# A change to a kernel

A Trainium2 kernel in raw Bass. Each change is traced through the code before it is run; then its result is given, and at the end why.

## The kernel

This version passes the check below. Parts that the changes do not touch are left out, as marked.

~~~python
from contextlib import ExitStack
import numpy as np
import concourse.bass as bass
from concourse import mybir
F32 = mybir.dt.float32
F32R = mybir.dt.float32r
F16 = mybir.dt.float16
I32 = mybir.dt.int32
ALU = mybir.AluOpType
ACT = mybir.ActivationFunctionType
AX = mybir.AxisListType
P = 128
C = 64
B, HH, WW = 4, 16, 16
N = HH * WW
T = B * N
NB = T // P
HALF = 512
BIG = 1.0e30
class Chain:
    def __init__(self, sem):
        self.sem, self.n, self.base = sem, 0, 0
    def __call__(self, eng, ins):
        ins.then_inc(self.sem, 1)
        self.n += 1
        eng.wait_ge(self.sem, self.n + self.base)
    def go_on(self, ins):
        ins.then_inc(self.sem, 1)
# ... lines 29 to 31 left out
class Shared:
    def __init__(self, nc, ctx):
        self.nc, self.ctx, self.sems, self.norms, self.backs, self.pads = nc, ctx, {}, 0, 0, 0
        self.dve_step = Chain(self.sem("dve_step"))
        self.act_step = Chain(self.sem("act_step"))
        sb = lambda name, shape: ctx.enter_context(nc.sbuf_tensor(name, shape, F32))
        self.X = sb("X", [P, NB, C])
# ... lines 39 to 42 left out
        self.XT = sb("XT", [C + 1, T])
        self.Y = sb("Y", [C, T])
        self.Y2 = sb("Y2", [P, HALF])
        self.ident = sb("ident", [P, P])
        self.PS = ctx.enter_context(nc.psum_tensor("PS", [P, 8, HALF], F32))
    def sem(self, name):
        if name not in self.sems:
# ... lines 50 to 56 stand in the diff
def over(ap, shape):
    return ap.unsqueeze(2).broadcast_to(shape)
def norm_vector(v, m, eps):
    k = m.norms + 1
    do = lambda ins: m.dve_step(v, ins)
    var, dev, rdev = (m.stat[:, j, :] for j in range(1, 4))
    full = [P, NB, C]
    for j in range(NB):
        m.dve_step.go_on(v.bn_stats(m.moments[:, j, 0:6], m.X[:, j, :]))
    v.wait_ge(m.dve_step.sem, m.dve_step.n)
    for j in range(NB):
        m.dve_step.go_on(v.bn_aggr(m.moments[:, j, 6:8], m.moments[:, j, 0:6]))
    v.wait_ge(m.dve_step.sem, m.dve_step.n)
    v.tensor_scalar(var.unsqueeze(2), m.moments[:, :, 7:8], eps, None, ALU.add).then_inc(m.sem("norm_var"), 1)
# ... lines 71 to 73 left out
    v.tensor_tensor(m.Xn[:], m.Xn[:], over(rdev, full), ALU.mult).then_inc(m.sem("norm_out"), 1)
    v.wait_ge(m.sem("norm_out"), k)
def norm_scalar(a, m, padded=None):
# ... lines 77 to 79 left out
    for h in range(2):
        a.wait_ge(m.sem("norm_turned"), 2 * (k - 1) + h + 1)
        a.copy(m.XT[0:C, h * HALF:(h + 1) * HALF], m.PS[0:C, h, :]).then_inc(m.sem("norm_xt"), 1)
    if padded is not None:
        a.wait_ge(m.sem("padded_zero"), m.pads + 1)
        for low in range(2):
# ... lines 86 to 92 left out
        last = t.transpose(m.PS[0:C, j // 4, (j % 4) * P:(j % 4 + 1) * P], m.Xn[:, j, :], m.ident[:])
# ... lines 94 to 96 left out
def back_tensor(t, m, stacked=False):
    t.wait_ge(m.sem("y_ready"), m.backs + 1)
    if stacked:
        for j in range(NB // 2):
            last = t.transpose(m.PS[:, 7, j * P:(j + 1) * P], m.Y2[:, j * P:(j + 1) * P], m.ident[:])
    else:
        for j in range(NB):
            last = t.transpose(m.PS[:, 7, j * C:(j + 1) * C], m.Y[:, j * P:(j + 1) * P], m.ident[0:C, 0:C])
    last.then_inc(m.sem("y_turned"), 1)
# ... lines 106 to 110 left out
def back_vector(v, m, stacked=False):
    y, view = turned_result(m, stacked)
    v.wait_ge(m.sem("y_turned"), m.backs + 1)
    m.dve_step(v, v.tensor_tensor(view(m.X), view(m.X), y, ALU.add))
def batch_stats_vector(v, m, rows, src, stats, agg, eps, gamma, beta, scale, shift, tag):
    do = lambda ins: m.dve_step(v, ins)
# ... lines 117 to 129 left out
def softmax_vector(v, m, p, rows, blocks, mx, tag, k):
    do = lambda ins: m.dve_step(v, ins)
    shape = [rows, blocks, 8]
    do(v.tensor_reduce(mx, p, AX.X, ALU.max))
    v.tensor_tensor(p, p, over(mx, shape), ALU.subtract).then_inc(m.sem(tag + "_less_max"), 1)
    v.wait_ge(m.sem(tag + "_exp"), k)
    do(v.tensor_reduce(mx, p, AX.X, ALU.add))
    do(v.reciprocal(mx, mx))
    do(v.tensor_tensor(p, p, over(mx, shape), ALU.mult))
# ... lines 139 to 141 left out
SENTINEL = -1.0e30
def top_mask_vector(v, m, p16, top8, marked, blocks, choices, keep, wide):
    do = lambda ins: m.dve_step(v, ins)
# ... lines 145 to 148 left out
    for b in range(blocks):
        do(v.match_replace(out=marked[:, b, 0:wide + 8 - keep], in_to_replace=top8[:, b, :],
                           in_values=p16[:, b, 0:wide + 8 - keep], imm_value=-2 * BIG))
    do(v.tensor_scalar(marked[:, :, 0:wide], marked[:, :, 0:wide], -1.5 * BIG, None, ALU.is_lt))
def load_stage(nc, m, w):
    with ExitStack() as ctx:
        xc = ctx.enter_context(nc.sbuf_tensor("xc", [C, T], F32))
        loaded = m.sem("loaded")
        block = ctx.enter_context(nc.Block())
        @block.sync
        def _(sp):
            sp.dma_start(m.ident[:], w["ident"]).then_inc(loaded, 16)
            sp.dma_start(xc[:].rearrange("c (b n) -> c b n", b=B), w["x"]).then_inc(loaded, 16)
            sp.dma_start(m.XT[C:C + 1, :], w["ones"]).then_inc(loaded, 16)
            sp.wait_ge(loaded, 48)
        @block.tensor
        def _(t):
            t.wait_ge(loaded, 48)
            for j in range(NB):
                last = t.transpose(m.PS[:, 0, j * C:(j + 1) * C], xc[:, j * P:(j + 1) * P], m.ident[0:C, 0:C])
            last.then_inc(m.sem("x_turned"), 1)
        @block.vector
        def _(v):
            v.wait_ge(m.sem("x_turned"), 1)
            m.dve_step(v, v.tensor_copy(m.X[:], m.PS[:, 0, :].rearrange("p (n c) -> p n c", n=NB)))
def store_stage(nc, m, w, out):
    with ExitStack() as ctx:
        xc = ctx.enter_context(nc.sbuf_tensor("xo", [C, T], F32))
        block = ctx.enter_context(nc.Block())
        @block.tensor
        def _(t):
            for j in range(NB):
                last = t.transpose(m.PS[0:C, j // 4, (j % 4) * P:(j % 4 + 1) * P], m.X[:, j, :], m.ident[:])
            last.then_inc(m.sem("out_turned"), 1)
        @block.vector
        def _(v):
            v.wait_ge(m.sem("out_turned"), 1)
            v.tensor_copy(xc[:].rearrange("c (k f) -> c k f", k=2), m.PS[0:C, 0:2, :]).then_inc(m.sem("out_ready"), 1)
        @block.sync
        def _(sp):
            sp.wait_ge(m.sem("out_ready"), 1)
            sp.dma_start(out, xc[:].rearrange("c (b n) -> c b n", b=B)).then_inc(m.sem("stored"), 16)
            sp.wait_ge(m.sem("stored"), 16)
# ... lines 192 to 198 stand in the diff
        dist_w, fc_w, bn = sb("dist_w", [C, EMB]), sb("fc_w", [C + 1, C]), sb("bn", [C, 2])
        left, right = sb("left", [DIST_ROWS, T]), sb("right", [DIST_ROWS, T])
        near = sb("near", [P, NB, N])
        work = sb("work", [P, NB, N])
        top8 = sb("top8", [P, NB, 3, 8])
        lin = sb("lin", [P, NB, C + 1])
        edge = sb("edge", [P, NB, C + 1])
        incT = sb("incT", [P, NB, N])
        deg = sb("deg", [P, 2, NB])
        mixed = sb("mixed", [P, NB, C])
# ... lines 209 to 214 stand in the diff
            sp.dma_start(dist_w[:], w["l0_dist_w"]).then_inc(S("w"), 16)
# ... lines 216 to 223 stand in the diff
                g.memset(buf[:], 0.0).then_inc(S("minus"), 1)
# ... lines 225 to 230 stand in the diff
            a.wait_ge(S("emb"), 1)
            for h in range(2):
                half = slice(h * HALF, (h + 1) * HALF)
                if h == 0:
                    a.wait_ge(S("minus"), 4)
                a.copy(right[0:EMB, half], m.PS[0:EMB, 2 + h, :]).then_inc(S("rows"), 1)
                a.mul(left[0:EMB, half], m.PS[0:EMB, 2 + h, :], 2.0).then_inc(S("rows"), 1)
                a.activation(left[32:32 + EMB, half], m.PS[0:EMB, 2 + h, :], ACT.Square).then_inc(S("rows"), 1)
                a.activation(right[64:64 + EMB, half], m.PS[0:EMB, 2 + h, :], ACT.Square).then_inc(S("rows"), 1)
            a.wait_ge(S("lin"), 1)
            a.copy(lin[:, :, 0:C], m.PS[:, 6, :].rearrange("p (n c) -> p n c", n=NB)).then_inc(S("lin_sb"), 1)
            for b in range(B):
                a.wait_ge(S("inc_turned"), b + 1)
                a.copy(incT[:, 2 * b:2 * b + 2, :], m.PS[:, 2 + b, :].rearrange("p (a n) -> p a n", a=2)).then_inc(S("incT"), 1)
            batch_stats_scalar(a, m, C, agg, "l0c_bn")
            a.wait_ge(m.sem("l0c_bn_affine"), 1)
            for h in range(2):
                part = slice(h * HALF, (h + 1) * HALF)
                a.activation(lo[:, part], m.PS[0:C, h, :], ACT.Identity, bias=aff[:, 1:2], scale=aff[:, 0:1]).then_inc(S("act"), 1)
                a.activation(sig[:, part], m.PS[0:C, h, :], ACT.Sigmoid, bias=aff[:, 1:2], scale=aff[:, 0:1]).then_inc(S("act"), 1)
# ... lines 251 to 298 left out
        def _(v):
# ... lines 300 to 303 left out
            for b in range(B):
# ... lines 305 to 307 left out
                step = m.dve_step
# ... lines 309 to 320 left out
            for j in range(2):
                for b in range(B):
                    d = work[:, 2 * b + j, j * P:(j + 1) * P]
                    ins = v.tensor_tensor(d, d, m.ident[:], ALU.max)
                    if (j, b) == (1, B - 1):
                        ins.then_inc(S("inc"), 1)
# ... lines 327 to 333 left out
            for h in range(2):
                ins = v.tensor_tensor(edge[:, 4 * h:4 * h + 4, 0:C], edge_ps[:, h, :, 0:C], over(deg[:, 0, 4 * h:4 * h + 4], [P, 4, C]), ALU.mult)
                ins.then_inc(S("edge_sb"), 1) if h else do(ins)
# ... lines 337 to 349 left out
            v.tensor_tensor(m.Y[:], lo[:], sig[:], ALU.mult).then_inc(m.sem("y_ready"), 1)
            back_vector(v, m)
    m.norms += 1
    m.backs += 1
# ... lines 354 to 540 stand in the diff
VG = P // KD
PAD1 = R1 // 2
def l1_conv_stage(nc, m, w):
    with ExitStack() as ctx:
        sb = lambda name, shape, dt=F32: ctx.enter_context(nc.sbuf_tensor("l1c_" + name, shape, dt))
        raw7, raw = sb("raw7", [2 * C, VD]), sb("raw", [2 * C, 7, P])
        hi7, lo7, hi, lo = sb("hi7", [2 * C, VD], F32R), sb("lo7", [2 * C, VD], F32R), sb("hi", [2 * C, 7, P], F32R), sb("lo", [2 * C, 7, P], F32R)
        xs, zeros = sb("xs", [2 * C, T], F32R), sb("zeros", [2 * C, 2])
# ... lines 549 to 551 left out
        pick = sb("pick", [P, HEADS1, 2, C])
# ... lines 553 to 561 left out
        S = lambda name: m.sem("l1c_" + name)
        rows_of = lambda j: VD if j == 0 else P
        bank = lambda j: 2 + 2 * (j % 3)
        block = ctx.enter_context(nc.Block())
        @block.sync
        def _(sp):
            for k in range(2):
                half = slice(k * C, (k + 1) * C)
# ... lines 570 to 592 left out
                g.tensor_tensor(high, whole, nothing.broadcast_to(whole.shape), ALU.add).then_inc(S("hi"), 1)
                g.wait_ge(S("hi"), k + 1)
                g.tensor_tensor(low, whole, high, ALU.subtract).then_inc(S("split"), 1)
# ... lines 596 to 629 left out
        def _(a):
# ... lines 631 to 633 left out
            def take(j):
                a.wait_ge(S("proj"), j + 1)
                a.copy(proj[:, j - 1, :].rearrange("p (k f) -> p k f", k=2), m.PS[:, bank(j):bank(j) + 2, :]).then_inc(S("taken"), 1)
# ... lines 637 to 644 left out
            for b in range(B):
                img = m.PS[0:VD, bank(0) + b // 2, (b % 2) * N:(b % 2 + 1) * N].rearrange("c (h w) -> c h w", h=HH)
                ins = a.activation(vimg[:, b, PAD1:PAD1 + HH, PAD1:PAD1 + WW], img, ACT.Identity, bias=aff7[:, 0, 1:2], scale=aff7[:, 0, 0:1])
# ... lines 648 to 677 left out
            v.tensor_tensor(xs[C:2 * C, :], m.XT[0:C, :], xs[0:C, :], ALU.subtract).then_inc(S("xs"), 1)
# ... lines 679 to 724 left out
            v.tensor_copy(m.Y[:].rearrange("c (k f) -> c k f", k=2), m.PS[0:C, 0:2, :]).then_inc(m.sem("y_ready"), 1)
# ... lines 726 to 730 left out
def l1_ffn_stage(nc, m, w):
    with ExitStack() as ctx:
        sb = lambda name, shape, dt=F32: ctx.enter_context(nc.sbuf_tensor("l1f_" + name, shape, dt))
        wr, br = sb("wr", [C, E1]), sb("br", [B, E1])
        raw, b1 = sb("raw", [2 * C, E1, F1]), sb("b1", [F1, E1])
        hi, lo = sb("hi", [2 * C, E1, F1], F32R), sb("lo", [2 * C, E1, F1], F32R)
        xs = sb("xs", [2 * C, T], F32R)
        zeros, zero = sb("zeros", [2 * C, 2]), sb("zero", [1, HALF])
        w2, b2 = sb("w2", [F1, E1, C]), sb("b2", [E1, C])
# ... lines 740 to 743 left out
        rt, mx = sb("rt", [B, 1, 16]), sb("mx", [B, 1])
        cap, capm = sb("cap", [B, E1]), sb("capm", [B, E1])
        top8, mark = sb("top8", [B, 1, 8]), sb("mark", [B, 1, 16])
        gateT, gateW = sb("gateT", [E1, B]), sb("gateW", [P, B, E1])
        w2g = sb("w2g", [F1, B, E1, C])
        hid = sb("hid", [P, 2 * E1, HALF])
        b2g = sb("b2g", [2 * C, B // 2])
        R = sb("R", [P, NB, C])
        S = lambda name: m.sem("l1f_" + name)
        nw = 8
        steps = [(h, e) for e in range(E1) for h in range(2)]
        block = ctx.enter_context(nc.Block())
        @block.sync
        def _(sp):
            for k in range(2):
                sp.dma_start(raw[k * C:(k + 1) * C, :, :], w["l1_w1"]).then_inc(S("raw"), 16)
            for dst, src in ((wr, "l1_wr"), (br, "l1_br"), (b1, "l1_b1"), (w2, "l1_w2"), (b2, "l1_b2"),
                             (lnw, "l1_ln"), (pickb, "pick4"), (ones, "ones4")):
                sp.dma_start(dst[:], w[src]).then_inc(S("w"), 16)
# ... lines 763 to 771 left out
                g.tensor_tensor(hi[:, part, :], raw[:, part, :], zeros[:, 0:1].unsqueeze(2).broadcast_to(shape), ALU.add).then_inc(S("hi"), 1)
                g.wait_ge(S("hi"), k + 1)
                g.tensor_tensor(lo[:, part, :], raw[:, part, :], hi[:, part, :], ALU.subtract).then_inc(S("split"), 1)
        @block.tensor
        def _(t):
            def up(j):
                h, e = steps[j]
                t.wait_ge(S("split"), e // (E1 // 2) + 1)
                if j >= 2:
                    t.wait_ge(S("hid"), j - 1)
                for part in (hi, lo):
                    last = t.matmul(m.PS[:, 2 + j % 2, :], part[:, e, :], xs[:, h * HALF:(h + 1) * HALF], start=(part is hi), stop=(part is lo))
                last.then_inc(S("up"), 1)
# ... lines 785 to 834 left out
                ins.then_inc(m.sem("y_ready"), 1) if s else m.act_step(a, ins)
# ... lines 836 to 846 left out
            v.tensor_tensor(xs[C:2 * C, :], m.XT[0:C, :], xs[0:C, :], ALU.subtract).then_inc(S("xs"), 1)
# ... lines 848 to 867 left out
            v.tensor_scalar(rt[:, 0, 0:E1], rt[:, 0, 0:E1], mx[:, 0:1], None, ALU.mult).then_inc(S("gate"), 1)
# ... lines 869 to 873 left out
            v.wait_ge(m.sem("y_turned"), m.backs + 1)
# ... lines 875 to 896 left out
PAIRS = [(dy, dx) for dy in (0, 2) for dx in range(3)]
QUAD = 32
def l2_conv_stage(nc, m, w):
    with ExitStack() as ctx:
        sb = lambda name, shape: ctx.enter_context(nc.sbuf_tensor("l2c_" + name, shape, F32))
# ... lines 902 to 922 left out
        S = lambda name: m.sem("l2c_" + name)
        nw = 8
        steps = [(s, g) for s in range(2) for g in range(HEADS2)]
        n = len(steps)
        block = ctx.enter_context(nc.Block())
        @block.sync
        def _(sp):
            for dst, src in ((hs, "l2_hs"), (dis, "dis"), (wqkv, "l2_wqkv"), (parity, "parity"), (head, "head"), (head8, "head8"),
                             (wo, "l2_wo"), (bn, "l2_bn")):
                sp.dma_start(dst[:], w[src]).then_inc(S("w"), 16)
# ... lines 933 to 1048 left out
            a.activation(m.Y[:], m.Y[:], ACT.Relu).then_inc(m.sem("y_ready"), 1)
        @block.gpsimd
        def _(g_):
            g_.memset(xp[:], 0.0).then_inc(m.sem("padded_zero"), 1)
            g_.wait_ge(m.sem("padded_zero"), m.pads + 1)
# ... lines 1054 to 1119 left out
        sb = lambda name, shape, dt=F32: ctx.enter_context(nc.sbuf_tensor("l2f_" + name, shape, dt))
        gw = sb("gw", [C + 1, E2])
        raw, w2, b1, b2 = sb("raw", [2 * C, E2, F2]), sb("w2", [P, E2, 2, C]), sb("b1", [P, E2, 2]), sb("b2", [E2, C])
        hi, lo = sb("hi", [2 * C, E2, F2], F32R), sb("lo", [2 * C, E2, F2], F32R)
        xs = sb("xs", [2 * C, T], F32R)
        zeros = sb("zeros", [2 * C, 2])
        prob, top8, mark = sb("prob", [P, NB, 16]), sb("top8", [P, NB, 8]), sb("mark", [P, NB, 16])
        mx, oh, chosen = sb("mx", [P, NB]), sb("oh", [P, NB, E2]), sb("chosen", [P, NB, E2], I32)
        prb, kept = sb("prb", [P, NB]), sb("kept", [P, NB])
        ohT, one, count = sb("ohT", [E2, T]), sb("one", [E2, T]), sb("count", [E2, T])
        hid = sb("hid", [P, 4, HALF])
        y, flag = sb("y", [P, NB, C]), sb("flag", [P, NB, C], I32)
        fill = sb("fill", [P, 3, NB, C])
        S = lambda name: m.sem("l2f_" + name)
        steps = [(e, h, j) for e in range(E2) for h in range(2) for j in range(2)]
        blocks = lambda bank: m.PS[:, bank, :].rearrange("p (n c) -> p n c", n=NB)
        full = [P, NB, C]
        block = ctx.enter_context(nc.Block())
        @block.sync
        def _(sp):
            for r in range(2):
                sp.dma_start(raw[r * C:(r + 1) * C, :, :], w["l2_w1"]).then_inc(S("raw"), 16)
            for dst, src in ((gw, "l2_gw"), (b1, "l2_b1"), (w2, "l2_w2"), (b2, "l2_b2")):
                sp.dma_start(dst[:], w[src]).then_inc(S("w"), 16)
        @block.gpsimd
        def _(g):
            g.memset(zeros[:], 0.0).then_inc(S("zeros"), 1)
            g.wait_ge(S("zeros"), 1)
            g.wait_ge(S("raw"), 32)
            for e in range(E2):
                g.tensor_tensor(hi[:, e, :], raw[:, e, :], zeros[:, 0:1].broadcast_to([2 * C, F2]), ALU.add).then_inc(S("hi"), 1)
                g.wait_ge(S("hi"), e + 1)
                g.tensor_tensor(lo[:, e, :], raw[:, e, :], hi[:, e, :], ALU.subtract).then_inc(S("split"), 1)
# ... lines 1153 to 1169 left out
            def down(q):
                e, h, j = steps[q]
                if h == 0 and j == 0 and e >= 2:
                    t.wait_ge(S("y"), e - 1)
                t.wait_ge(S("hid"), q + 1)
                for k in range(NB // 2):
                    last = t.matmul(blocks(6 + e % 2)[:, 4 * h + k, :], hid[:, q % 4, k * P:(k + 1) * P], w2[:, e, j, :],
                                    start=(h == 0 and j == 0 and k == 0), stop=(h == 1 and j == 1 and k == NB // 2 - 1), skip_group_check=True)
                last.then_inc(S("down"), 1)
# ... lines 1179 to 1220 left out
            v.tensor_tensor(xs[C:2 * C, :], m.XT[0:C, :], xs[0:C, :], ALU.subtract).then_inc(S("xs"), 1)
# ... lines 1222 to 1260 left out
KB = SEGW // P
# ... lines 1262 to 1269 left out
        sb = lambda name, shape, dt=F32: ctx.enter_context(nc.sbuf_tensor("l3k_" + name, shape, dt))
# ... lines 1271 to 1273 left out
        self.below, self.fill, self.groups = sb("below", [P, SEGS + 1]), sb("fill", [P, SEGS]), sb("groups", [P, GROUPS])
# ... lines 1275 to 1278 left out
    def sem(self, name):
        return self.m.sem("l3k_" + name)
    def load(self, sp, w):
        for j in range(2):
            sp.dma_start(self.edge[:, j, :], w["edges"][j].rearrange("(p n) -> p n", p=P)).then_inc(self.sem("w"), 16)
    def code_vector(self, v):
        S, do, edge, code, key = self.sem, lambda ins: self.m.dve_step(v, ins), self.edge, self.code, self.key
        v.wait_ge(S("w"), 32)
        do(v.tensor_scalar(key[:], edge[:, 1, :], float(T), 1.0, ALU.mult, ALU.add))
        do(v.scalar_tensor_tensor(out=code[:], in0=edge[:, 0, :], scalar=float(T - 1), in1=key[:], op0=ALU.min, op1=ALU.add))
        do(v.tensor_scalar(key[:], code[:], float(SEGS * CODES), None, ALU.is_le))
        do(v.tensor_reduce(self.groups[:], key[:].rearrange("p (g n) -> p g n", g=GROUPS), AX.X, ALU.add))
        v.tensor_reduce(self.most[:, 0:1], self.groups[:], AX.X, ALU.add).then_inc(S("fill"), 1)
        v.tensor_reduce(self.most[:, 1:2], self.groups[:], AX.X, ALU.max).then_inc(S("fill"), 1)
        do(v.memset(self.packed[:], 0.0))
        do(v.scalar_tensor_tensor(out=key[:], in0=code[:], scalar=float(SEGS * CODES), in1=code[:], op0=ALU.is_le, op1=ALU.mult))
# ... lines 1295 to 1306 left out
        t.wait_ge(self.sem("fill"), 2)
# ... lines 1308 to 1310 left out
        S, do, m = self.sem, lambda ins: self.m.dve_step(v, ins), self.m
# ... lines 1312 to 1360 left out
        def _(sp):
            for dst, src in ((w4, "l3_w4"), (w2, "l3_w2"), (w1, "l3_w1"), (so4, "l3_so4"), (so, "l3_so"), (keep, "keep")):
                sp.dma_start(dst[:], w[src]).then_inc(S("w"), 16)
            codes.load(sp, w)
        @block.gpsimd
        def _(g):
            g.memset(xp[:], 0.0).then_inc(m.sem("padded_zero"), 1)
            g.wait_ge(m.sem("padded_zero"), m.pads + 1)
            g.memset(pp[:], 0.0).then_inc(S("pp_zero"), 1)
# ... lines 1370 to 1440 left out
        def _(sp):
            sp.dma_start(iota[:], w["iota"]).then_inc(S("w"), 16)
            for dst, src in ((wg, "l3_wg"), (vecs, "l3_vecs")):
                sp.dma_start(dst[:], w[src]).then_inc(m.sem("l3f_w"), 16)
# ... lines 1445 to 1530 left out
            def take(s):
                a.wait_ge(S("segment"), s + 1)
                for k in range(KB):
                    for h in range(2):
                        a.copy(count[:, KB * s + k, h * HALF:(h + 1) * HALF], m.PS[:, 2 * KB * (s % AGO) + 2 * k + h, :]).then_inc(S("count"), 1)
# ... lines 1536 to 1561 left out
def l3_stage(nc, m, w):
    with ExitStack() as outer:
        count = outer.enter_context(nc.sbuf_tensor("l3_count", [P, NB, T], F32))
# ... lines 1565 to 1574 left out
def l3_attend(nc, m, w, ctx, count, countT, wg, vecs):
# ... lines 1576 to 1609 left out
    def _(sp):
        sp.dma_start(ring[0:16, 0, :], w["pick16"]).then_inc(S("picks"), 16)
        sp.dma_start(ring[0:8, 1, 0:HALF], w["pick8"]).then_inc(S("picks"), 16)
        for dst, src in ((w1[:], w["l3_fw1"]), (b1[:], w["l3_fb1"]), (w2[:], w["l3_fw2"]), (b2[:], w["l3_fb2"].unsqueeze(0))):
            sp.dma_start(dst, src).then_inc(S("experts_w"), 16)
    @block.gpsimd
    def _(g):
        with g.Fori(0, NB // 2) as i:
            for u in range(RING3):
                if u % HEADS3 in POOL_HEADS:
                    g.wait_ge(S("exp"), RING3 * i + (u + 1))
                    g.sem_inc(S("pool_turn"), 1)
                    g.tensor_tensor(ring[:, u, :], ring[:, u, :], counts_of(i, u), ALU.mult).then_inc(S("e_pool"), 1)
# ... lines 1623 to 1689 left out
    def _(a):
# ... lines 1691 to 1713 left out
        def turn(i, u, last=False):
# ... lines 1715 to 1732 left out
    def _(v):
# ... lines 1734 to 1762 left out
        for q in range(8):
            h, f = q // 2, q % 2
            half = slice(f * HALF, (f + 1) * HALF)
# ... lines 1766 to 1785 left out
        def turn(i, u, last=False):
# ... lines 1787 to 1804 left out
        full = [P, NB, HF3]
# ... lines 1806 to 1823 left out
        do(v.tensor_reduce(mx[:], score[:, :, 0:E3], AX.X, ALU.max))
        v.tensor_tensor(score[:, :, 0:E3], score[:, :, 0:E3], over(mx[:], [P, NB, E3]), ALU.subtract).then_inc(S("less_max"), 1)
        v.wait_ge(S("top_exp"), 1)
        do(v.tensor_tensor(gate[:], score[:, :, 0:E3], mark[:, :, 0:E3], ALU.mult))
        do(v.tensor_reduce(mx[:], gate[:], AX.X, ALU.add))
        do(v.reciprocal(mx[:], mx[:]))
        do(v.tensor_tensor(gate[:], gate[:], over(mx[:], [P, NB, E3]), ALU.mult))
        v.wait_ge(S("experts"), 1)
        gated = lambda e: ring[:, e, 0:HALF].rearrange("p (n c) -> p n c", n=NB)
        for e in range(E3):
# ... lines 1834 to 1845 stand in the diff
def tap_pairs(taps):
    rest = taps.shape[3:]
    out = np.zeros((2, C, len(PAIRS)) + rest, np.float32)
    for j, (dy, dx) in enumerate(PAIRS):
        for low in range(2):
            if dy + low < 3:
                out[low, :, j] = taps[dy + low, dx]
    return out.reshape((P, len(PAIRS)) + rest)
def layout(i):
    f = np.float32
    a = {k: np.asarray(v) for k, v in i.items()}
    w = {"ident": np.eye(P, dtype=f), "ones": np.ones((1, T), f),
         "sel16": np.tile(np.repeat(np.eye(8, dtype=f), C, axis=1), (2, 1)).reshape(16, 8, C)}
# ... lines 1859 to 1882 left out
    pick = np.zeros((VG, KD, HEADS1, 2, HEADS1, 2, VG), f)
# ... lines 1884 to 1896 left out
    w["pick16"] = np.tile(np.repeat(np.eye(8, dtype=f), P, axis=1), (2, 1))
# ... lines 1898 to 1945 left out
~~~

## The check

Each version is built for the chip and then run in the instruction-level simulator with its race detector on. The run must end, and the outputs must be finite and agree with the reference within bounds. A version can fail by a data race, a semaphore race, a deadlock, NaN or inf, wrong values, a read of memory that it has not written, or a refusal by the build. The simulator fills memory that was never written with NaN and refuses most reads of bytes that still belong to an earlier tile.

## Change 1, to the kernel above

~~~diff
--- before.py
+++ after.py
@@ -50,7 +50,7 @@
             self.sems[name] = self.nc.alloc_semaphore(name)
         return self.sems[name]
     def retire(self):
-        kept = ("dve_step", "act_step", "norm_", "y_", "padded_zero")
+        kept = ("dve_step", "act_step", "norm_", "y_", "padded_zero", "early_")
         done = [n for n in self.sems if not n.startswith(kept)]
         self.nc.clear_and_free_semaphores([self.sems.pop(n) for n in done])
         self.nc.all_engine_barrier()
@@ -192,7 +192,7 @@
 EMB, NEAR = 16, 24
 FAR2 = float(np.nextafter(np.float32(100.0), np.float32(200.0)))
 DIST_ROWS = 64 + EMB
-def l0_conv_stage(nc, m, w):
+def l0_conv_stage(nc, m, w, ew):
     k = m.norms + 1
     with ExitStack() as ctx:
         sb = lambda name, shape: ctx.enter_context(nc.sbuf_tensor("l0c_" + name, shape, F32))
@@ -209,6 +209,7 @@
         stats, agg, aff = sb("stats", [C, 2, 6]), sb("agg", [C, 8]), sb("aff", [C, 2])
         sig, lo = sb("sig", [C, T]), sb("lo", [C, T])
         S = lambda name: m.sem("l0c_" + name)
+        ew.whole(nc, ctx)
         block = ctx.enter_context(nc.Block())
         @block.sync
         def _(sp):
@@ -216,8 +217,10 @@
             sp.dma_start(fc_w[:], w["l0_fc_w"]).then_inc(S("w"), 16)
             sp.dma_start(bn[:], w["l0_bn"]).then_inc(S("w"), 16)
             sp.wait_ge(S("w"), 48)
+            ew.load(sp, w)
         @block.gpsimd
         def _(g):
+            ew.ready(g)
             for k, buf in enumerate((left, right)):
                 if k:
                     g.wait_ge(S("minus"), 2 * k)
@@ -225,6 +228,8 @@
                 g.wait_ge(S("minus"), 2 * k + 1)
                 at = 64 if buf is left else 32
                 g.memset(buf[at:at + EMB, :], -1.0).then_inc(S("minus"), 1)
+            g.wait_ge(S("minus"), 4)
+            ew.split(g)
         @block.scalar
         def _(a):
             norm_scalar(a, m)
@@ -354,187 +359,269 @@
 E0, HID = 8, 682
 HP = -(-HID // -(-HID // P))
 HT = [(j * HP, min(HP, HID - j * HP)) for j in range(-(-HID // HP))]
-RING0 = 3
-def l0_ffn_stage(nc, m, w):
+RAWS = 2
+RING0, HIDS, LAG = 3, 4, 3
+class L0Weights:
+    def __init__(self, nc, ctx, m):
+        sb = lambda name, shape, dt=F32: ctx.enter_context(nc.sbuf_tensor("l0w_" + name, shape, dt))
+        self.m = m
+        self.hi, self.lo = sb("hi", [2 * C, E0, 2, HID], F32R), sb("lo", [2 * C, E0, 2, HID], F32R)
+        self.w2p = sb("w2p", [P, E0, len(HT), 2 * C], F32R)
+        self.rw, self.sel = sb("rw", [C, E0]), sb("sel", [2 * E0, E0, P])
+        self.zeros = sb("zeros", [P, 2])
+    def whole(self, nc, ctx):
+        sb = lambda name, shape: ctx.enter_context(nc.sbuf_tensor("l0w_" + name, shape, F32))
+        self.raw = [sb(f"raw{s}", [2 * C, 2, HID]) for s in range(RAWS)]
+        self.w2 = sb("w2", [P, E0, len(HT), C])
+    def sem(self, name):
+        return self.m.sem("early_" + name)
+    def load(self, sp, w):
+        S, full, tail = self.sem, HT[:-1], HT[-1]
+        sp.wait_ge(S("w2_zero"), 1)
+        for e in range(E0):
+            if e >= RAWS:
+                sp.wait_ge(S("split"), e - RAWS + 1)
+            for k, name in enumerate(("l0_w1", "l0_w3")):
+                for r in range(2):
+                    sp.dma_start(self.raw[e % RAWS][r * C:(r + 1) * C, k, :], w[name][e]).then_inc(S(f"raw{e % RAWS}"), 16)
+            sp.dma_start(self.w2[0:HP, e, 0:len(full), :], w["l0_w2"][e, 0:len(full) * HP, :].rearrange("(k p) c -> p k c", p=HP)).then_inc(S(f"w2_{e}"), 16)
+            sp.dma_start(self.w2[0:tail[1], e, len(full), :], w["l0_w2"][e, tail[0]:HID, :]).then_inc(S(f"w2_{e}"), 16)
+            if e == 0:
+                sp.dma_start(self.rw[:], w["l0_rw"]).then_inc(S("rw"), 16)
+                sp.dma_start(self.sel[:], w["pick16"].rearrange("r (e p) -> r e p", e=E0)).then_inc(S("rw"), 16)
+    def ready(self, g):
+        g.memset(self.w2[:, :, len(HT) - 1, :], 0.0).then_inc(self.sem("w2_zero"), 1)
+        g.memset(self.zeros[:], 0.0).then_inc(self.sem("zeros"), 1)
+        g.wait_ge(self.sem("zeros"), 1)
+    def split(self, g):
+        S = self.sem
+        for e in range(E0):
+            raw, hi, lo = self.raw[e % RAWS], self.hi[:, e], self.lo[:, e]
+            g.wait_ge(S(f"raw{e % RAWS}"), 64 * (e // RAWS + 1))
+            g.tensor_tensor(hi, raw[:], self.zeros[:].unsqueeze(2).broadcast_to([2 * C, 2, HID]), ALU.add).then_inc(S("hi"), 1)
+            g.wait_ge(S("hi"), 2 * e + 1)
+            g.tensor_tensor(lo, raw[:], hi, ALU.subtract).then_inc(S("split"), 1)
+            w2, high, low = self.w2[0:HP, e], self.w2p[0:HP, e, :, 0:C], self.w2p[0:HP, e, :, C:2 * C]
+            g.wait_ge(S(f"w2_{e}"), 32)
+            g.tensor_tensor(high, w2, self.zeros[0:HP, 0:1].unsqueeze(2).broadcast_to([HP, len(HT), C]), ALU.add).then_inc(S("hi"), 1)
+            g.wait_ge(S("hi"), 2 * e + 2)
+            g.tensor_tensor(low, w2, high, ALU.subtract).then_inc(S("split2"), 1)
+def l0_ffn_stage(nc, m, w, ew):
     with ExitStack() as ctx:
         sb = lambda name, shape, dt=F32: ctx.enter_context(nc.sbuf_tensor("l0f_" + name, shape, dt))
-        rw, sel, pick = sb("rw", [C, E0]), sb("sel", [2 * E0, E0, C]), sb("pick", [2 * E0, E0, C], F32R)
+        pick = sb("pick", [2 * E0, E0, P], F32R)
         gate_hi, pair = sb("gate_hi", [P, NB, E0], F32R), sb("pair", [P, NB, 2 * E0])
         prob, top8, mark = sb("prob", [P, NB, 16]), sb("top8", [P, NB, 8]), sb("mark", [P, NB, 16])
         mx, gate, gateT = sb("mx", [P, NB]), sb("gate", [P, NB, E0]), sb("gateT", [2 * E0, T], F32R)
-        xg = sb("xg", [C, 4, T])
         xs = sb("xs", [2 * C, T], F32R)
-        xgs = sb("xgs", [2 * C, E0, T], F32R)
-        raw = [sb(f"raw{s}", [2 * C, 2, HID]) for s in range(2)]
-        hi = [sb(f"hi{s}", [2 * C, 2, HID], F32R) for s in range(2)]
-        lo = [sb(f"lo{s}", [2 * C, 2, HID], F32R) for s in range(2)]
-        w2 = [sb(f"w2_{s}", [P, len(HT), C]) for s in range(2)]
-        silu, hid = sb("silu", [P, RING0, HALF]), sb("hid", [P, RING0, HALF])
-        zero, zeros = sb("zero", [1, HALF]), sb("zeros", [2 * C, 2])
+        silu, hid = sb("silu", [P, RING0, HALF]), sb("hid", [P, HIDS, HALF])
+        hid_hi, hid_lo = sb("hid_hi", [P, HIDS, HALF], F32R), sb("hid_lo", [P, HIDS, HALF], F32R)
+        ysb, part, acc = sb("ysb", [P, 2, 2, HALF]), sb("part", [P, 2, HALF]), sb("acc", [P, 2, HALF])
+        fold = sb("fold", [P, C])
         S = lambda name: m.sem("l0f_" + name)
-        full, tail = HT[:-1], HT[-1]
-        steps = [(s, j, h) for s in range(2) for j in range(len(HT)) for h in range(2)]
+        NJ = len(HT)
+        steps = [(e, h, j) for e in range(E0) for h in range(2) for j in range(NJ)]
         n = len(steps)
+        slots = [("logits", 0)]
+        for q, (e, h, j) in enumerate(steps):
+            slots.append(("step", q))
+            if (e, h, j) == (0, 1, NJ - 1):
+                slots.append(("turn", 0))
+            if e >= 1 and (h, j) == (1, 2):
+                slots.append(("gate", e - 1))
+        slots.append(("gate", E0 - 1))
+        slot_of = {s: r for r, s in enumerate(slots)}
+        banks = lambda r: (2 + 2 * (r % RING0), 3 + 2 * (r % RING0))
+        by_dve = [q % 4 == 2 and q >= 2 * NJ for q in range(n)]
+        low_count = lambda q: (S("low_dve") if by_dve[q] else S("low_pool"), sum(x == by_dve[q] for x in by_dve[:q + 1]))
         block = ctx.enter_context(nc.Block())
-        def load(sp, e, s):
-            for k, name in enumerate(("l0_w1", "l0_w3")):
-                for r in range(2):
-                    sp.dma_start(raw[s][r * C:(r + 1) * C, k, :], w[name][bass.ds(e, 1)].rearrange("e c h -> (e c) h")).then_inc(S(f"raw{s}"), 16)
-        def load2(sp, e, s):
-            sp.dma_start(w2[s][0:HP, 0:len(full), :], w["l0_w2"][bass.ds(e, 1), 0:len(full) * HP, :].rearrange("e (k p) c -> (e p) k c", p=HP)).then_inc(S(f"w2_{s}"), 16)
-            sp.dma_start(w2[s][0:tail[1], len(full), :], w["l0_w2"][bass.ds(e, 1), tail[0]:HID, :].rearrange("e p c -> (e p) c")).then_inc(S(f"w2_{s}"), 16)
-        @block.sync
-        def _(sp):
-            sp.dma_start(rw[:], w["l0_rw"]).then_inc(S("w"), 16)
-            sp.dma_start(sel[:], w["sel16"]).then_inc(S("w"), 16)
-            for s in range(2):
-                load(sp, s, s)
-                load2(sp, s, s)
-            with sp.Fori(0, E0 // 2 - 1) as i:
-                for s in range(2):
-                    sp.wait_ge(S("split"), 2 * i + (s + 1))
-                    load(sp, 2 * i + (2 + s), s)
-                    sp.wait_ge(S("slot_free"), 2 * i + (s + 3))
-                    load2(sp, 2 * i + (2 + s), s)
-        def split(g, i, s):
-            g.wait_ge(S(f"raw{s}"), 64 * i + 64)
-            g.wait_ge(S("slot_free"), 2 * i + (s + 1))
-            g.tensor_tensor(hi[s][:], raw[s][:], zeros[:].unsqueeze(2).broadcast_to([2 * C, 2, HID]), ALU.add).then_inc(S("hi"), 1)
-            g.wait_ge(S("hi"), 2 * i + (s + 1))
-            g.tensor_tensor(lo[s][:], raw[s][:], hi[s][:], ALU.subtract).then_inc(S("split"), 1)
         @block.gpsimd
         def _(g):
-            g.memset(zeros[:], 0.0).then_inc(S("zeros"), 1)
-            g.wait_ge(S("zeros"), 1)
-            for s in range(2):
-                split(g, 0, s)
-            for e in range(1, E0, 2):
-                g.wait_ge(*((S("split"), 2) if e == 1 else (S("xgs_lo_odd"), e // 2)))
-                g.wait_ge(S("xgs_hi"), e + 1)
-                g.tensor_tensor(xgs[C:2 * C, e, :], xg[:, e % 4, :], xgs[0:C, e, :], ALU.subtract).then_inc(S("xgs_lo_odd"), 1)
-            g.wait_ge(S("xgs_lo_odd"), E0 // 2)
-            with g.Fori(0, E0 // 2 - 1) as i:
-                for s in range(2):
-                    split(g, i + 1, s)
+            def add(e, h):
+                g.wait_ge(S("part"), 2 * e + h + 1)
+                if e == 0:
+                    g.tensor_tensor(acc[:, h, :], part[:, h, :], ew.zeros[:, 0:1].broadcast_to([P, HALF]), ALU.add).then_inc(S("acc"), 1)
+                else:
+                    g.wait_ge(S("acc"), 2 * (e - 1) + h + 1)
+                    g.tensor_tensor(acc[:, h, :], acc[:, h, :], part[:, h, :], ALU.add).then_inc(S("acc"), 1)
+            for q, (e, h, j) in enumerate(steps):
+                k = HT[j][1]
+                if not by_dve[q]:
+                    g.wait_ge(S("hid_hi"), q + 1)
+                    if q >= HIDS:
+                        g.wait_ge(S("down"), q - HIDS + 1)
+                    g.tensor_tensor(hid_lo[0:k, q % HIDS, :], hid[0:k, q % HIDS, :], hid_hi[0:k, q % HIDS, :], ALU.subtract).then_inc(S("low_pool"), 1)
+                if e >= 1 and h == 1 and j >= NJ - 2:
+                    add(e - 1, j - (NJ - 2))
         @block.tensor
         def _(t):
             norm_tensor(t, m)
-            t.wait_ge(S("zero"), 1)
-            t.matmul(m.PS[:, 0, :], zero[:, 0:P], zero[:], start=True, stop=False, skip_group_check=True).then_inc(S("slot_free"), 2)
-            t.wait_ge(S("w"), 32)
+            def fill(r):
+                kind, at = slots[r]
+                if r >= RING0:
+                    t.wait_ge(S("free"), r - RING0 + 1)
+                one, two = banks(r)
+                if kind == "logits":
+                    t.wait_ge(m.sem("early_rw"), 32)
+                    for j in range(NB):
+                        last = t.matmul(m.PS[:, one, j * E0:(j + 1) * E0], m.XT[0:C, j * P:(j + 1) * P], ew.rw[:], start=True, stop=True)
+                elif kind == "turn":
+                    t.wait_ge(S("gate"), 1)
+                    for j in range(NB):
+                        last = t.transpose(m.PS[0:2 * E0, (one, two)[j // 4], (j % 4) * P:(j % 4 + 1) * P], pair[:, j, :], m.ident[:])
+                elif kind == "gate":
+                    if at == 0:
+                        t.wait_ge(S("gateT"), 1)
+                        t.wait_ge(S("pick"), 1)
+                    for h in range(2):
+                        last = t.matmul(m.PS[:, (one, two)[h], :], pick[:, at, :], gateT[:, h * HALF:(h + 1) * HALF], start=True, stop=True)
+                else:
+                    e, h, j = steps[at]
+                    if at == 0:
+                        t.wait_ge(S("xs"), 2)
+                    if h == 0 and j == 0:
+                        t.wait_ge(m.sem("early_split"), e + 1)
+                    a, k = HT[j]
+                    for z in range(2):
+                        for half in (ew.hi, ew.lo):
+                            last = t.matmul(m.PS[0:k, (one, two)[z], :], half[:, e, z, a:a + k], xs[:, h * HALF:(h + 1) * HALF],
+                                            start=(half is ew.hi), stop=(half is ew.lo))
+                last.then_inc(S("up"), 1)
+            def down(q):
+                e, h, j = steps[q]
+                k = HT[j][1]
+                if h == 0 and j == 0:
+                    t.wait_ge(m.sem("early_split2"), e + 1)
+                if j == 0 and 2 * e + h >= 2:
+                    t.wait_ge(S("ysb"), 2 * e + h - 1)
+                t.wait_ge(S("hid_hi"), q + 1)
+                for x in (hid_hi, hid_lo):
+                    if x is hid_lo:
+                        t.wait_ge(*low_count(q))
+                    last = t.matmul(m.PS[:, h, :], ew.w2p[0:k, e, j, :], x[0:k, q % HIDS, :],
+                                    start=(j == 0 and x is hid_hi), stop=(j == NJ - 1 and x is hid_lo))
+                last.then_inc(S("down"), 1)
+            for r, (kind, at) in enumerate(slots):
+                fill(r)
+                if kind == "step" and at >= LAG:
+                    down(at - LAG)
+            for q in range(n - LAG, n):
+                down(q)
+            t.wait_ge(S("acc"), 2 * E0 - 1)
+            t.wait_ge(m.sem("y_ready"), m.backs + 1)
+            t.wait_ge(S("fold"), 1)
             for j in range(NB):
-                last = t.matmul(m.PS[:, 2, j * E0:(j + 1) * E0], m.XT[0:C, j * P:(j + 1) * P], rw[:], start=True, stop=True)
-            last.then_inc(S("logits"), 1)
-            t.wait_ge(S("gate"), 1)
-            for j in range(NB):
-                last = t.transpose(m.PS[0:2 * E0, 6 + j // 4, (j % 4) * P:(j % 4 + 1) * P], pair[:, j, :], m.ident[:])
-            last.then_inc(S("gate_turned"), 1)
-            t.wait_ge(S("gateT"), 1)
-            t.wait_ge(S("pick"), 1)
-            for e in range(E0):
-                for h in range(2):
-                    if e >= 2:
-                        t.wait_ge(S("xg"), 2 * (e - 1))
-                    last = t.matmul(m.PS[0:C, 2 + 2 * (e % 2) + h, :], pick[:, e, :], gateT[:, h * HALF:(h + 1) * HALF], start=True, stop=True)
-                last.then_inc(S("gate_wide"), 1)
-            t.wait_ge(S("xs"), 2)
-            t.wait_ge(S("xgs_lo"), E0 // 2)
-            t.wait_ge(S("xgs_lo_odd"), E0 // 2)
-            with t.Fori(0, E0 // 2) as i:
-                def up(q):
-                    s, j, h = steps[q]
-                    at, k = HT[j]
-                    if h == 0 and j == 0:
-                        t.wait_ge(S("split"), 2 * i + (s + 1))
-                    if q >= RING0:
-                        t.wait_ge(S("hid"), n * i + (q - RING0 + 1))
-                    half = slice(h * HALF, (h + 1) * HALF)
-                    for z in range(2):
-                        x = xs[:, half] if z == 0 else xgs[:, bass.ds(2 * i + s, 1), half].rearrange("c e n -> c (e n)")
-                        for part in (hi, lo):
-                            last = t.matmul(m.PS[0:k, 2 + 2 * (q % RING0) + z, :], part[s][:, z, at:at + k], x, start=(part is hi), stop=(part is lo))
-                    last.then_inc(S("up"), 1)
-                def down(q):
-                    s, j, h = steps[q]
-                    k = HT[j][1]
-                    if h == 0 and j == 0:
-                        t.wait_ge(S(f"w2_{s}"), 32 * i + 32)
-                    t.wait_ge(S("hid"), n * i + (q + 1))
-                    ins = t.matmul(m.PS[h * C:(h + 1) * C, 0, :], w2[s][0:k, j, :], hid[0:k, q % RING0, :], start=False, stop=False,
-                                   skip_group_check=True)
-                    ins.then_inc(S("y"), 1)
-                    return ins
-                up(0)
-                up(1)
-                for q in range(n):
-                    if q + 2 < n:
-                        up(q + 2)
-                    down(q)
-                    if q in (n // 2 - 1, n - 1):
-                        t.matmul(m.PS[:, 1, 0:4], zero[:, 0:P], zero[:, 0:4], start=True, stop=True).then_inc(S("slot_free"), 1)
-            t.matmul(m.PS[:, 0, :], zero[:, 0:P], zero[:], start=False, stop=True, skip_group_check=True).then_inc(S("sum"), 1)
-            back_tensor(t, m, stacked=True)
+                last = t.matmul(m.PS[:, 7, j * C:(j + 1) * C], acc[:, j // 4, (j % 4) * P:(j % 4 + 1) * P], fold[:], start=True, stop=True)
+            last.then_inc(m.sem("y_turned"), 1)
         @block.scalar
         def _(a):
             norm_scalar(a, m)
             a.wait_ge(m.sem("norm_xt"), 2 * m.norms + 2)
             a.copy(xs[0:C, :], m.XT[0:C, :]).then_inc(S("xs"), 1)
+            a.wait_ge(m.sem("early_rw"), 32)
+            a.copy(pick[:], ew.sel[:]).then_inc(S("pick"), 1)
             softmax_scalar(a, m, prob[:, :, 0:E0], "l0f", 1)
-            a.wait_ge(S("w"), 32)
-            a.copy(pick[:], sel[:]).then_inc(S("pick"), 1)
-            a.wait_ge(S("gate_turned"), 1)
-            a.copy(gateT[:].rearrange("e (k f) -> e k f", k=2), m.PS[0:2 * E0, 6:8, :]).then_inc(S("gateT"), 1)
-            for e in range(E0):
-                a.wait_ge(S("xg"), 2 * e + 2)
-                a.copy(xgs[0:C, e, :], xg[:, e % 4, :]).then_inc(S("xgs_hi"), 1)
-            with a.Fori(0, E0 // 2) as i:
-                for q, (s, j, h) in enumerate(steps):
-                    k = HT[j][1]
-                    a.wait_ge(S("up"), n * i + (q + 1))
-                    if q >= RING0:
-                        a.wait_ge(S("hid"), n * i + (q - RING0 + 1))
-                    a.activation(silu[0:k, q % RING0, :], m.PS[0:k, 2 + 2 * (q % RING0), :], ACT.Silu).then_inc(S("silu"), 1)
+            def high(q):
+                k = HT[steps[q][2]][1]
+                a.wait_ge(S("free"), slot_of["step", q] + 1)
+                if q >= HIDS:
+                    a.wait_ge(S("down"), q - HIDS + 1)
+                a.copy(hid_hi[0:k, q % HIDS, :], hid[0:k, q % HIDS, :]).then_inc(S("hid_hi"), 1)
+            def take(e, h):
+                if e >= 2:
+                    a.wait_ge(S("part"), 2 * (e - 2) + h + 1)
+                a.wait_ge(S("down"), (2 * e + h + 1) * NJ)
+                a.copy(ysb[:, e % 2, h, :], m.PS[:, h, :]).then_inc(S("ysb"), 1)
+            for r, (kind, q) in enumerate(slots):
+                if kind != "step":
+                    continue
+                e, h, j = steps[q]
+                k = HT[j][1]
+                a.wait_ge(S("up"), r + 1)
+                if q >= RING0:
+                    a.wait_ge(S("free"), slot_of["step", q - RING0] + 1)
+                a.activation(silu[0:k, q % RING0, :], m.PS[0:k, banks(r)[0], :], ACT.Silu).then_inc(S("silu"), 1)
+                if q:
+                    high(q - 1)
+                if j == LAG and q > LAG:
+                    take(*((e, 0) if h else (e - 1, 1)))
+            high(n - 1)
+            take(E0 - 1, 1)
         @block.vector
         def _(v):
             do = lambda ins: m.dve_step(v, ins)
-            v.memset(zero[:], 0.0).then_inc(S("zero"), 1)
+            go = m.dve_step.go_on
+            def upto():
+                v.wait_ge(m.dve_step.sem, m.dve_step.n)
+            def routing(at):
+                both = (2 * at % NB, 2 * at % NB + 1)
+                if at < 4:
+                    for b in both:
+                        go(v.max(top8[:, b, :], prob[:, b, 0:E0 + 6]))
+                elif at == 4:
+                    upto()
+                    do(v.memset(top8[:, :, 2:8], SENTINEL))
+                    for b in range(2):
+                        go(v.match_replace(out=mark[:, b, 0:E0 + 6], in_to_replace=top8[:, b, :], in_values=prob[:, b, 0:E0 + 6], imm_value=-2 * BIG))
+                elif at < 8:
+                    for b in both:
+                        go(v.match_replace(out=mark[:, b, 0:E0 + 6], in_to_replace=top8[:, b, :], in_values=prob[:, b, 0:E0 + 6], imm_value=-2 * BIG))
+                elif at == 8:
+                    upto()
+                    do(v.tensor_scalar(mark[:, :, 0:E0], mark[:, :, 0:E0], -1.5 * BIG, None, ALU.is_lt))
+                    do(v.tensor_tensor(gate[:], prob[:, :, 0:E0], mark[:, :, 0:E0], ALU.mult))
+                    do(v.tensor_reduce(mx[:], gate[:], AX.X, ALU.add))
+                elif at == 9:
+                    do(v.tensor_scalar(mx[:], mx[:], 1e-9, None, ALU.add))
+                    do(v.reciprocal(mx[:], mx[:]))
+                    do(v.tensor_tensor(gate[:], gate[:], over(mx[:], [P, NB, E0]), ALU.mult))
+                elif at == 10:
+                    do(v.tensor_copy(gate_hi[:], gate[:]))
+                    do(v.tensor_copy(pair[:, :, 0:E0], gate_hi[:]))
+                    v.tensor_tensor(pair[:, :, E0:2 * E0], gate[:], gate_hi[:], ALU.subtract).then_inc(S("gate"), 1)
+            do(v.memset(prob[:, :, E0:E0 + 6], SENTINEL))
+            v.tensor_tensor(fold[:], m.ident[:, 0:C], m.ident[:, C:2 * C], ALU.add).then_inc(S("fold"), 1)
             norm_vector(v, m, 1e-5)
-            v.wait_ge(S("logits"), 1)
-            do(v.tensor_copy(prob[:, :, 0:E0], m.PS[:, 2, 0:NB * E0].rearrange("p (n e) -> p n e", n=NB)))
-            softmax_vector(v, m, prob[:, :, 0:E0], P, NB, mx[:], "l0f", 1)
-            top_mask_vector(v, m, prob, top8, mark, NB, E0, 2, E0)
-            do(v.tensor_tensor(gate[:], prob[:, :, 0:E0], mark[:, :, 0:E0], ALU.mult))
-            do(v.tensor_reduce(mx[:], gate[:], AX.X, ALU.add))
-            do(v.tensor_scalar(mx[:], mx[:], 1e-9, None, ALU.add))
-            do(v.reciprocal(mx[:], mx[:]))
-            do(v.tensor_tensor(gate[:], gate[:], over(mx[:], [P, NB, E0]), ALU.mult))
-            do(v.tensor_copy(gate_hi[:], gate[:]))
-            do(v.tensor_copy(pair[:, :, 0:E0], gate_hi[:]))
-            v.tensor_tensor(pair[:, :, E0:2 * E0], gate[:], gate_hi[:], ALU.subtract).then_inc(S("gate"), 1)
             v.wait_ge(S("xs"), 1)
             v.tensor_tensor(xs[C:2 * C, :], m.XT[0:C, :], xs[0:C, :], ALU.subtract).then_inc(S("xs"), 1)
-            def low_half(e):
-                v.wait_ge(S("xgs_hi"), e + 1)
-                v.tensor_tensor(xgs[C:2 * C, e, :], xg[:, e % 4, :], xgs[0:C, e, :], ALU.subtract).then_inc(S("xgs_lo"), 1)
-            for e in range(E0):
-                v.wait_ge(S("gate_wide"), e + 1)
-                if e >= 4:
-                    v.wait_ge(S("xgs_lo_odd" if e % 2 else "xgs_lo"), e // 2 - 1)
-                for h in range(2):
-                    half = slice(h * HALF, (h + 1) * HALF)
-                    v.tensor_tensor(xg[:, e % 4, half], m.PS[0:C, 2 + 2 * (e % 2) + h, :], m.XT[0:C, half], ALU.mult).then_inc(S("xg"), 1)
-                if e % 2:
-                    low_half(e - 1)
-            with v.Fori(0, E0 // 2) as i:
-                for q, (s, j, h) in enumerate(steps):
+            v.wait_ge(S("up"), 1)
+            v.tensor_copy(prob[:, :, 0:E0], m.PS[:, banks(0)[0], 0:NB * E0].rearrange("p (n e) -> p n e", n=NB)).then_inc(S("free"), 1)
+            v.wait_ge(S("free"), 1)
+            softmax_vector(v, m, prob[:, :, 0:E0], P, NB, mx[:], "l0f", 1)
+            for r, (kind, at) in enumerate(slots[1:], 1):
+                one, two = banks(r)
+                if kind == "turn":
+                    v.wait_ge(S("up"), r + 1)
+                    v.tensor_copy(gateT[:].rearrange("e (k f) -> e k f", k=2), m.PS[0:2 * E0, one:two + 1, :]).then_inc(S("gateT"), 1)
+                    v.wait_ge(S("gateT"), 1)
+                    v.sem_inc(S("free"), 1)
+                elif kind == "gate":
+                    v.wait_ge(S("up"), r + 1)
+                    for h in range(2):
+                        v.wait_ge(S("ysb"), 2 * at + h + 1)
+                        if at:
+                            v.wait_ge(S("acc"), 2 * (at - 1) + h + 1)
+                        v.tensor_tensor(part[:, h, :], ysb[:, at % 2, h, :], m.PS[:, (one, two)[h], :], ALU.mult).then_inc(S("part"), 1)
+                    v.wait_ge(S("part"), 2 * at + 2)
+                    v.sem_inc(S("free"), 1)
+                    if at == E0 - 1:
+                        for h, done in enumerate((S("acc"), m.sem("y_ready"))):
+                            v.wait_ge(S("acc"), 2 * (E0 - 1) + h)
+                            v.tensor_tensor(acc[:, h, :], acc[:, h, :], part[:, h, :], ALU.add).then_inc(done, 1)
+                else:
+                    e, h, j = steps[at]
                     k = HT[j][1]
-                    v.wait_ge(S("silu"), n * i + (q + 1))
-                    if q >= RING0:
-                        v.wait_ge(S("y"), n * i + (q - RING0 + 1))
-                    v.tensor_tensor(hid[0:k, q % RING0, :], silu[0:k, q % RING0, :], m.PS[0:k, 3 + 2 * (q % RING0), :], ALU.mult).then_inc(S("hid"), 1)
-            v.wait_ge(S("sum"), 1)
-            v.tensor_copy(m.Y2[:], m.PS[:, 0, :]).then_inc(m.sem("y_ready"), 1)
-            back_vector(v, m, stacked=True)
+                    v.wait_ge(S("silu"), at + 1)
+                    if at >= HIDS:
+                        v.wait_ge(S("down"), at - HIDS + 1)
+                    v.tensor_tensor(hid[0:k, at % HIDS, :], silu[0:k, at % RING0, :], m.PS[0:k, two, :], ALU.mult).then_inc(S("free"), 1)
+                    if at and by_dve[at - 1]:
+                        b = at - 1
+                        kb = HT[steps[b][2]][1]
+                        v.wait_ge(S("hid_hi"), b + 1)
+                        v.tensor_tensor(hid_lo[0:kb, b % HIDS, :], hid[0:kb, b % HIDS, :], hid_hi[0:kb, b % HIDS, :], ALU.subtract).then_inc(S("low_dve"), 1)
+                    routing(at)
+            back_vector(v, m)
     m.norms += 1
     m.backs += 1
 KD, HEADS1, VD, R1 = 16, 4, 16, 7
@@ -1834,12 +1921,18 @@
             do(v.tensor_tensor(gated(e), expert[:, :, e, :], gate[:, :, e:e + 1].broadcast_to([P, NB, C]), ALU.mult))
         for e in range(E3):
             do(v.tensor_tensor(m.X[:], m.X[:], gated(e), ALU.add))
-STAGES = [l0_conv_stage, l0_ffn_stage, l1_conv_stage, l1_ffn_stage, l2_conv_stage, l2_ffn_stage, l3_stage]
-def build(nc, w, out, upto=None):
+STAGES = [l1_conv_stage, l1_ffn_stage, l2_conv_stage, l2_ffn_stage, l3_stage]
+def build(nc, w, out):
     with ExitStack() as ctx:
         m = Shared(nc, ctx)
         load_stage(nc, m, w)
-        for stage in STAGES[:upto]:
+        with ExitStack() as early:
+            ew = L0Weights(nc, early, m)
+            l0_conv_stage(nc, m, w, ew)
+            m.retire()
+            l0_ffn_stage(nc, m, w, ew)
+            m.retire()
+        for stage in STAGES:
             stage(nc, m, w)
             m.retire()
         store_stage(nc, m, w, out)
~~~

### Trace

1. Hunks in order.
   - `retire` keeps names starting `early_`.
   - `l0_conv_stage` takes `ew`, allocates `raw0`, `raw1` and `w2` scratch, and loads on sync. Pool runs `ready` first and `split` last.
   - `L0Weights` holds F32R `hi`, `lo`, `w2p`, plus `rw`, `sel`, `zeros`.
   - `l0_ffn_stage` is rewritten: slots over bank pairs (2,3), (4,5), (6,7), down sums in banks 0 and 1, gate applied after the down projection, and the result folded into bank 7.
   - `build` runs the two l0 stages inside `early`.

2. Space per partition, conv stage.
   - `hi` and `lo` are 8·2·682·4 = 43,648 B each, `w2p` is 8·6·128·4 = 24,576, `sel` is 4,096, and `rw` and `zeros` are 40, so about 116,008.
   - Scratch is 2·5,456 + 12,288 = 23,200. The printed l0c tensors come to 48,416 and the shared ones to about 17,300.
   - The total is near 204,900 B against about 208 KiB (212,992), with roughly 8 KB spare. The ffn stage adds 61,984 to the held weights, which is less. Space is enough.

3. Loader. HP = 114, NJ = 6, tail = 112 rows.
   - `raw{e%2}` gets four DMAs of 16 per expert. Pool waits `64*(e//2+1)`: 64 for e=0, 128 for e=2, 256 for e=6.
   - Could DMAs of e=0 and e=2 mix on one semaphore? Sync waits `early_split` >= e-1 before e=2, and Pool reached split 1 only after 64, so they cannot.
   - Each `w2_{e}` has its own semaphore, 32 in all.

4. Are rows 112 and 113 of `w2` block 5 written before Pool reads `self.w2[0:HP, e]`? `g.memset(self.w2[:, :, len(HT) - 1, :], 0.0)` covers them. Sync waits `w2_zero` before the tail DMA, whose completion Pool waits on. `hi` counts per expert are 2e+1 and 2e+2, matching both waits. Operands are SBUF with equal start partitions, and the F32R rounding add is the form used before.

5. Stage boundary. The last Pool subtract (`split2` = 8) is waited on only in the ffn stage, while conv scratch is handed over. Can ffn writes hit what it reads? If allocation follows the printed order, scratch `w2` starts 48,416+10,912 = 59,328 above the conv base, and its e=7 part starts at 70,080. The ffn tensors end at 61,984. That read lies clear even without counting the block's closing barrier. `w2p` itself is not reused, and `t.wait_ge(m.sem("early_split2"), e + 1)` guards its use. `rw` and `sel` may still be landing; PE and ACT both wait `early_rw` 32.

6. Slots: logits r=0, steps 0..11 at r=1..12, turn at r=13, steps from 12 at r=q+2, gate 0 at r=23 after q=20. `free` must rise once per slot, in order.
   - The logits copy raises it once, and each step's `hid` multiply once.
   - Turn and gate use `v.sem_inc`, which the sequencer executes. Could it overtake an engine increment? `v.wait_ge(S("gateT"), 1)` and `v.wait_ge(S("part"), 2 * at + 2)` stand before it, and Vector is strict FIFO, so earlier increments have landed.
   - `fill(r)` waiting r-2 therefore means slot r-3 is read. A step's Silu read is covered because DVE waits `silu` before `free`.

7. First trips on PE: logits in bank 2, step 0 in (4,5), step 1 in (6,7), step 2 in (2,3) after `free` 1. Step 0 also waits `xs` 2, given by ACT then DVE. After fill(step 3) comes down(0), which needs `hid_hi` 1. ACT issues high(0) after Silu 1, whose slot is filled already. DVE at=4 waits `down` 1, issued after fill(step 3). No cycle here.

8. Turn. PE waits `gate` 1, which comes from `routing(10)` after step 10. DVE there needs `down` 7, and down(6) follows fill(step 9). The turn is filled after step 11, so it resolves.
   - Routing coverage: maxima at 0..3 cover blocks 0..7. Replacement at 4 covers blocks 0 and 1, and 5, 6, 7 cover (2,3), (4,5), (6,7).
   - `upto()` precedes the `top8` memset and the compare. The sentinel columns 8..13 are set by the opening memset. The slice width 14 equals the old wide+8-keep.

9. Hid rings of four. Does waiting `down(q-4)` protect `hid`, which PE never reads? down(q-4) requires both `hid_hi` and the matching low count, and these come from the readers of `hid`. For q = 14, 18, ..., 94 the low half is on DVE at step q+1. high(q) follows Silu q+1, which is already filled. The last, 94, is issued at 95. Step 95 is Pool's.

10. Banks 0 and 1. Group G=2e+h uses bank h. down(6G) waits `ysb` G-1, meaning groups 0..G-2 were copied.
    - The copy of G-2 is issued at q = 6G-3 on ACT and waits `down` 6(G-1), issued by fill(6G-4). This moves forward.
    - Example G=2: down(12) waits `ysb` 1; `take(0,0)` at q=9 waits `down` 6.
    - `start` appears only on j=0 high and `stop` on j=5 low, so the bank's bits are cleared once per group. Norm's use of these banks ended before ACT's first `hid_hi`.

11. Gate and sum. gate(at) waits `ysb` 2at+1 and 2at+2. The second comes from q=12(at+1)+3, while the slot follows q=12(at+1)+8.
    - `part` is rewritten only after `acc` 2(at-1)+h+1, that is, after Pool's add. Pool's adds sit at (e,1,4) and (e,1,5), after the gate slot.
    - `ysb` reuse waits `part` of e-2.
    - At the end Pool brings `acc` to 14. DVE waits 14, adds to make 15, waits 15, then raises `y_ready`. PE waits 15 and `y_ready` 2 (backs = 1). The increments from two engines are ordered.

12. Tail. After fill(gate 7), downs 93..95 run. high(95) waits its slot and `down` 92; down(91) is behind fill(94), and DVE at 95 needs only that same 92. The final take waits `down` 96. All are reachable.

13. Values. `pick16` seen as (e p) gives `sel[r,e,p]` = 1 where r%8 = e, so both gate parts are added on 128 rows. Rows 0..63 of the sum hold hidden times high `w2`, and rows 64..127 the low. `fold` has ones at p=c and p=c+64 and adds them. Scaling after the down projection equals scaling the `w3` input, because that branch is linear. Bank 7 columns j·64 match the unstacked layout of `back_tensor`. The body of `turned_result` is left out, though `stacked` defaults to False in both.

14. Removed waits: `zero`, `w`, the `xg` family and `slot_free` go with their buffers. XT is read by PE after `norm_tensor`, whose closing lines are left out. The old code also read XT there with no printed wait, and ACT's own `norm_xt` wait still stands.

15. Weighing. No fault was found. The riskiest new access is the ring reuse of `hid`/`hid_lo` shared by Pool, DVE, ACT and PE, closed by `v.wait_ge(S("down"), at - HIDS + 1)`. The remaining doubt is in hidden lines and in space accounting. The version is expected to pass.

Verdict before the run: it passes the check (chance of passing: 83 in 100).

### Result

The version passed the check. It also gave the right result on a Trainium2 chip.

## Why change 1 passed

A near version failed with a semaphore race:

~~~text
SemaphoreRace: SP (I-113) increments semaphore 107:early_w2_0 from 32 to 48 and is not ordered after Pool (I-168)'s wait for it >= 32, which can be met by SP (I-98) (incremented it to 16), SP (I-99) (incremented it to 32) and also by SP (I-99) (incremented it to 32) and this update: on hardware the wait may pass after either.
~~~

From that version to this one:

~~~diff
--- before.py
+++ after.py
@@ -385,6 +385,6 @@
                 for r in range(2):
                     sp.dma_start(self.raw[e % RAWS][r * C:(r + 1) * C, k, :], w[name][e]).then_inc(S(f"raw{e % RAWS}"), 16)
-            sp.dma_start(self.w2[0:HP, e, 0:len(full), :], w["l0_w2"][e, 0:len(full) * HP, :].rearrange("(k p) c -> p k c", p=HP)).then_inc(S(f"w2_{e % RAWS}"), 16)
-            sp.dma_start(self.w2[0:tail[1], e, len(full), :], w["l0_w2"][e, tail[0]:HID, :]).then_inc(S(f"w2_{e % RAWS}"), 16)
+            sp.dma_start(self.w2[0:HP, e, 0:len(full), :], w["l0_w2"][e, 0:len(full) * HP, :].rearrange("(k p) c -> p k c", p=HP)).then_inc(S(f"w2_{e}"), 16)
+            sp.dma_start(self.w2[0:tail[1], e, len(full), :], w["l0_w2"][e, tail[0]:HID, :]).then_inc(S(f"w2_{e}"), 16)
             if e == 0:
                 sp.dma_start(self.rw[:], w["l0_rw"]).then_inc(S("rw"), 16)
@@ -403,5 +403,5 @@
             g.tensor_tensor(lo, raw[:], hi, ALU.subtract).then_inc(S("split"), 1)
             w2, high, low = self.w2[0:HP, e], self.w2p[0:HP, e, :, 0:C], self.w2p[0:HP, e, :, C:2 * C]
-            g.wait_ge(S(f"w2_{e % RAWS}"), 32 * (e // RAWS + 1))
+            g.wait_ge(S(f"w2_{e}"), 32)
             g.tensor_tensor(high, w2, self.zeros[0:HP, 0:1].unsqueeze(2).broadcast_to([HP, len(HT), C]), ALU.add).then_inc(S("hi"), 1)
             g.wait_ge(S("hi"), 2 * e + 2)
@@ -508,5 +508,6 @@
             for q in range(n - LAG, n):
                 down(q)
-            t.wait_ge(S("acc"), 2 * E0)
+            t.wait_ge(S("acc"), 2 * E0 - 1)
+            t.wait_ge(m.sem("y_ready"), m.backs + 1)
             t.wait_ge(S("fold"), 1)
             for j in range(NB):
@@ -605,7 +606,7 @@
                     v.sem_inc(S("free"), 1)
                     if at == E0 - 1:
-                        for h in range(2):
+                        for h, done in enumerate((S("acc"), m.sem("y_ready"))):
                             v.wait_ge(S("acc"), 2 * (E0 - 1) + h)
-                            v.tensor_tensor(acc[:, h, :], acc[:, h, :], part[:, h, :], ALU.add).then_inc(S("acc"), 1)
+                            v.tensor_tensor(acc[:, h, :], acc[:, h, :], part[:, h, :], ALU.add).then_inc(done, 1)
                 else:
                     e, h, j = steps[at]
~~~

The place most easily broken is the `w2` handover from sync to Pool. Sync may load expert e after `sp.wait_ge(S("split"), e - RAWS + 1)`. Pool raises `split` before it reaches its `w2` wait for the same expert. At `split` 1, sync is therefore free to issue expert 2's loads while expert 0's two `w2` DMAs may still be landing.

The near version used `w2_{e % RAWS}`, so experts 0 and 2 shared `early_w2_0`. The message shows this: I-98 and I-99 raise it to 16 and 32, and I-113, likely expert 2's first `w2` load, raises it to 48 unordered with I-168's wait for 32. The deciding rule is in the message, and the Trainium skill's DMA page explains it. A DMA's increments arrive engine by engine, so a later DMA on the same semaphore can fill the count before an earlier one has landed. Pool could then round `w2` bytes not yet loaded; that harm is not run.

Here each expert has `S(f"w2_{e}")`, fed by exactly two DMAs, and `g.wait_ge(S(f"w2_{e}"), 32)` needs both in full. The `raw{e % RAWS}` semaphores may stay shared, because Pool's wait on them precedes the `split` increment that releases the next load.

The trace in hindsight. The forecast was right. Step 3 decided it: "Each `w2_{e}` has its own semaphore, 32 in all" names the closing line, and its `raw` argument is the ordering that a shared `w2` semaphore lacked. It did not say that `split` is raised before the `w2` wait, which is why separate names are needed. The recount agrees: 48,416, 23,200, 116,008 and 61,984 bytes; 96 steps; gate 0 at r=23; `acc` reaching 14 from Pool and 15 after DVE. Step 5 assumed allocation order and step 2 estimated the shared tensors; step 13 left `turned_result` unseen, and step 14 the end of `norm_tensor`. The pass and the right result on the chip settle the fit, and show no fault from those unseen lines in these runs.

To carry over. When DMA loads for successive slots share a semaphore, check that the next load is ordered after the consumer's wait on it, or after the increments which that wait counts. If another buffer's release lets the producer run on before either, give each slot's load in flight its own semaphore, or hold the next load until one of the two holds.
